# A change to a kernel

A Trainium2 kernel in raw Bass. Each change is traced through the code before it is run; then its result is given, and at the end why.

## The inputs

From the reference program:

~~~python
kernel_name = 'mk_metaformer_d4_conv_nhwc256_r2_9624d7'
~~~

The reference program's inputs, by name, type and shape:

~~~text
x: float32 [8, 32, 32, 128]
L0_conv_w1: float32 [128, 16]
L0_conv_b1: float32 [16]
L0_conv_w2: float32 [16, 128]
L0_conv_b2: float32 [128]
L0_conv_gamma: float32 [128]
L0_conv_beta: float32 [128]
L0_conv_moving_mean: float32 [128]
L0_conv_moving_var: float32 [128]
L0_ffn_gate_w: float32 [128, 8]
L0_ffn_gate_b: float32 [8]
L0_ffn_w1: float32 [8, 128, 512]
L0_ffn_b1: float32 [8, 512]
L0_ffn_w2: float32 [8, 512, 128]
L0_ffn_b2: float32 [8, 128]
L1_conv_W1: float32 [128, 32]
L1_conv_b1: float32 [32]
L1_conv_W2: float32 [32, 72]
L1_conv_b2: float32 [72]
L1_ffn_Wg: float32 [128, 8]
L1_ffn_bg: float32 [8]
L1_ffn_W1: float32 [8, 128, 512]
L1_ffn_b1: float32 [8, 512]
L1_ffn_W2: float32 [8, 512, 128]
L1_ffn_b2: float32 [8, 128]
L2_conv_base_weight: float32 [128, 128]
L2_conv_spline_weight: float32 [128, 128, 9]
L2_conv_spline_scaler: float32 [128, 128]
L2_conv_bn_base_gamma: float32 [128]
L2_conv_bn_base_beta: float32 [128]
L2_conv_bn_base_mean: float32 [128]
L2_conv_bn_base_var: float32 [128]
L2_conv_bn_spline_gamma: float32 [128]
L2_conv_bn_spline_beta: float32 [128]
L2_conv_bn_spline_mean: float32 [128]
L2_conv_bn_spline_var: float32 [128]
L2_ffn_gate_w: float32 [128, 8]
L2_ffn_gate_b: float32 [8]
L2_ffn_W1: float32 [8, 128, 256]
L2_ffn_b1: float32 [8, 256]
L2_ffn_W2: float32 [8, 256, 128]
L2_ffn_b2: float32 [8, 128]
L3_conv_W: float32 [128, 128]
L3_ffn_gate_w: float32 [128, 16]
L3_ffn_gate_b: float32 [16]
L3_ffn_w1: float32 [16, 128, 256]
L3_ffn_w2: float32 [16, 128, 256]
L3_ffn_w3: float32 [16, 256, 128]
~~~

## The kernel

This version passes the check below. Parts that the changes do not touch are left out, as marked.

~~~python
from contextlib import ExitStack
import numpy as np
import concourse.bass as bass
from concourse import mybir
ALU = mybir.AluOpType
ACT = mybir.ActivationFunctionType
AX = mybir.AxisListType
F32 = mybir.dt.float32
BF16 = mybir.dt.bfloat16
I32 = mybir.dt.int32
P = 128
C = 128
B, HH, WW = 8, 32, 32
IMG = HH * WW
N = B * IMG
NT = N // P
TPB = IMG // P
BANK = 512
# ... lines 19 to 32 left out
        self.base = 0
class Chain:
    def __init__(self, eng, sem, before):
        self.eng, self.sem, self.before, self.n = eng, sem, before, 0
    def note(self, ins):
        self.n += 1
        ins.then_inc(self.sem.h, 1)
    def settle(self):
        self.eng.wait_ge(self.sem.h, self.before + self.n)
    def link(self, ins):
        self.note(ins)
        self.settle()
def past(i, k):
    return not isinstance(i, int) or i >= k
# ... lines 47 to 63 left out
def spelled_out(n, unroll, body):
    for i in range(n):
        body(i, i % unroll)
class Core:
    def __init__(self, nc, ctx, ins, out):
        self.nc, self.ctx, self.ins, self.out = nc, ctx, ins, out
        self.sems = {}
        def sb(name, shape, dt=F32):
            return ctx.enter_context(nc.sbuf_tensor(name, shape, dt))
        self.sb = sb
        self.x = sb("residual", [P, NT, C])
        self.ch = sb("channel_major", [P, B * 34 * 34])
        self.rows0 = sb("rows_first_choice", [P, NT, ROW])
        self.rows1 = sb("rows_second_choice", [P, NT, ROW])
        self.wts = sb("expert_weights", [P, 12288])
        self.ps = ctx.enter_context(nc.psum_tensor("psum", [P, 8, BANK], F32))
        self.xn = self.flat(self.rows0)[:, 0:N].rearrange("p (t c) -> p t c", c=C)
        self.mixed = self.flat(self.rows1)[:, 0:N]
        self.ident = sb("identity", [P, P])
# ... lines 83 to 93 left out
        self.eps3, self.eps5, self.eps6, self.eps7 = (self.eps[:, j:j + 1] for j in range(4))
# ... lines 95 to 104 left out
    def flat(t):
        return t[:].rearrange("p t c -> p (t c)")
    def sem(self, name):
        if name not in self.sems:
            self.sems[name] = Sem(self.ctx.enter_context(self.nc.semaphore(name)))
        return self.sems[name]
    def advance(self, **counts):
        for name, n in counts.items():
            self.sems[name].base += n
def constants(k):
    nc = k.nc
    s_set = k.sem("const_set")
    s_made = k.sem("const_made")
    s_x = k.sem("x_loaded")
    x_dram = k.ins["x"].rearrange("b h w c -> (b h w) c").rearrange("(t p) c -> p t c", p=P)
    with ExitStack() as ctx, nc.Block() as block:
# ... lines 121 to 134 left out
        def _(dve):
            dve.memset(k.ident[:], 0.0).then_inc(s_set.h, 1)
# ... lines 137 to 148 left out
        def _(pool):
            pool.wait_ge(s_set.h, 4)
            pool.affine_select(out=k.ident[:], in_=k.ident[:], compare_op=ALU.not_equal, fill=1.0, base=0,
# ... lines 152 to 160 left out
            pool.iota(k.token_id[:], pattern=[[2 * P, NT], [1, 2]], base=0, channel_multiplier=2).then_inc(s_made.h, 1)
            pool.iota(k.token_id1[:], pattern=[[P, NT]], base=0, channel_multiplier=1)
    k.advance(const_set=5, const_made=8, x_loaded=16 * (B + 2))
STAT_OPS = 6
def finish_stats(dve, k, ch, tiles=slice(0, NT)):
    mean, var4, spare = k.mean[:, tiles], k.var4[:, tiles], k.rstd[:, tiles]
    def col(j):
        return k.stats[:, tiles, j]
    ch.note(dve.tensor_tensor(mean, col(1), col(4), ALU.add))
    ch.note(dve.tensor_tensor(var4, col(1), col(4), ALU.subtract))
    ch.note(dve.tensor_tensor(spare, col(2), col(5), ALU.add))
    ch.settle()
    ch.note(dve.tensor_scalar(mean, mean, 0.5, None, ALU.mult))
    ch.link(dve.tensor_tensor(var4, var4, var4, ALU.mult))
    ch.link(dve.scalar_tensor_tensor(out=var4, in0=spare, scalar=4.0 / C, in1=var4, op0=ALU.mult, op1=ALU.add))
# ... lines 176 to 185 stand in the diff
    def when(name, n):
# ... lines 187 to 207 stand in the diff
            for b in range(B):
                ch = Chain(dve, s["norm_step"], s["norm_step"].base + b * per)
                tiles = slice(b * TPB, (b + 1) * TPB)
# ... lines 211 to 219 stand in the diff
            ch.settle()
            finish_stats(dve, k, ch)
            dve.wait_ge(*when("root_ready", 1))
            dve.reciprocal(k.rstd[:], k.rstd[:]).then_inc(s["rstd_ready"].h, 1)
            dve.wait_ge(*when("rstd_ready", 1))
            dve.scalar_tensor_tensor(out=k.var4[:], in0=k.mean[:], scalar=-1.0, in1=k.rstd[:], op0=ALU.mult,
                                     op1=ALU.mult).then_inc(s["rstd_ready"].h, 1)
# ... lines 227 to 241 stand in the diff
                    bank, at = 2 * (b % 2) + t // 4, (t % 4) * P
                    ins = pe.transpose(k.ps[:, bank, at:at + P], k.xn[:, b * TPB + t, :], k.ident[:])
                ins.then_inc(s["turned"].h, 1)
        @block.scalar
        def _(act):
            act.wait_ge(*when("norm_step", B * per + STAT_OPS))
            act.activation(k.rstd[:], k.var4[:], ACT.Sqrt, bias=k.eps6, scale=0.25).then_inc(s["root_ready"].h, 1)
            act.wait_ge(*when("rstd_ready", 2))
# ... lines 250 to 259 stand in the diff
                if padded:
                    ins = act.activation(ch4[:, b, 1:33, 1:33], turned.rearrange("p a (h w) -> p (a h) w", w=WW), ACT.Copy)
                else:
                    ins = act.activation(k.ch[:, b * IMG:(b + 1) * IMG], turned.rearrange("p a n -> p (a n)"), ACT.Copy)
                ins.then_inc(s["turned_copied"].h, 1)
            normalise(0)
            for b in range(B):
# ... lines 267 to 276 stand in the diff
        k.advance(border_cleared=1)
def ffn_inputs(k, layer):
    i = k.ins
    if layer == 0:
        return i["L0_ffn_gate_w"], i["L0_ffn_gate_b"], i["L0_ffn_w1"], i["L0_ffn_b1"], i["L0_ffn_w2"], i["L0_ffn_b2"]
    if layer == 1:
        return i["L1_ffn_Wg"], i["L1_ffn_bg"], i["L1_ffn_W1"], i["L1_ffn_b1"], i["L1_ffn_W2"], i["L1_ffn_b2"]
    if layer == 2:
        return i["L2_ffn_gate_w"], i["L2_ffn_gate_b"], i["L2_ffn_W1"], i["L2_ffn_b1"], i["L2_ffn_W2"], i["L2_ffn_b2"]
    return i["L3_ffn_gate_w"], i["L3_ffn_gate_b"], i["L3_ffn_w1"], i["L3_ffn_w2"], i["L3_ffn_w3"], None
ROUTE_STATS = 1 + TPB + STAT_OPS
class Router:
    BANK_A, BANK_B = 6, 7
    def __init__(self, k, layer, ctx, mixed, mixed_ready, room=None):
        nc, f = k.nc, FFN[layer]
        self.k, self.nc, self.layer, self.f = k, nc, layer, f
        self.mixed, self.mixed_ready = mixed, mixed_ready
        self.E, self.K = E, K = f["E"], f["K"]
        self.T = N * K // P + E
# ... lines 296 to 301 left out
        self.s = {n: k.sem(n) for n in names}
        taken = 0
        def sb(name, shape, dt=F32):
            nonlocal taken
            size = int(np.prod(shape[1:]))
            if room is None or dt == BF16 or taken + size > room.shape[1]:
                return ctx.enter_context(nc.sbuf_tensor(f"{name}_{layer}", shape, dt))[:]
            view = room[:, taken:taken + size]
            taken += size
            view = view if dt == F32 else view.bitcast(dt)
            if len(shape) == 2:
                return view
            letters = "abc"[:len(shape) - 1]
            return view.rearrange(f"p ({' '.join(letters)}) -> p {' '.join(letters)}",
                                  **{x: n for x, n in zip(letters, shape[1:])})
        self.gw = sb("gate_w", [P, E])
        self.gb = sb("gate_b", [P, E])
        self.turned = sb("turned_rows", [P, IMG])
# ... lines 320 to 335 left out
        self.ntf = sb("tiles", [P, 3, E])
        self.plan = self.turned[:, 0:3 * 144].rearrange("p (a n) -> p a n", a=3)
        self.rows = [k.rows0, k.rows1]
    def when(self, name, n):
        return self.s[name].h, self.s[name].base + n
# ... lines 341 to 349 left out
    def load_weights(self, sp):
        for dst, src in expert_weight_loads(self.k, self.layer):
            sp.dma_start(dst, src).then_inc(self.s["weights_loaded"].h, 16)
    def turn_back(self, pe, b):
        sem, n = self.mixed_ready(b)
        pe.wait_ge(sem.h, n)
# ... lines 356 to 358 left out
        for t in range(TPB):
            bank, at = (self.BANK_A, self.BANK_B)[t // 4], (t % 4) * P
            ins = pe.transpose(self.k.ps[:, bank, at:at + P], mixed[:, t * P:(t + 1) * P], self.k.ident[:])
        ins.then_inc(self.s["mix_turned"].h, 1)
    def turn_rows(self, pe, b):
        pe.wait_ge(*self.when("rows_ready", b + 1))
        for t in range(TPB):
            bank, at = (self.BANK_A, self.BANK_B)[t // 4], (t % 4) * P
# ... lines 367 to 387 left out
    def reset(self, dve):
        dve.memset(self.k.counts[:], 0.0).then_inc(self.s["route_reset"].h, 1)
        dve.memset(self.msk[:], 0.0).then_inc(self.s["route_reset"].h, 1)
        dve.wait_ge(*self.when("route_reset", 2))
    def add(self, dve, b):
        k, tiles = self.k, slice(b * TPB, (b + 1) * TPB)
        ch = Chain(dve, self.s["add_step"], self.s["add_step"].base + b * ROUTE_STATS)
        dve.wait_ge(*self.when("mix_turned", b + 1))
        xs = k.x[:, tiles, :].rearrange("p t c -> p (t c)")
        both = k.ps[:, self.BANK_A:self.BANK_B + 1, :].rearrange("p a n -> p (a n)")
# ... lines 398 to 403 left out
    def norm(self, dve, b):
        k, tiles = self.k, slice(b * TPB, (b + 1) * TPB)
        dve.wait_ge(*self.when("route_root", b + 1))
        dve.reciprocal(k.rstd[:, tiles], k.rstd[:, tiles]).then_inc(self.s["route_rstd"].h, 1)
# ... lines 408 to 412 left out
        for c in range(self.K):
            src = k.token_id1[:, tiles] if self.K == 1 else k.token_id[:, tiles, c]
# ... lines 415 to 418 left out
        ch = Chain(dve, self.s["choose_step"], self.s["choose_step"].base + b * self.choose_ops)
# ... lines 420 to 442 left out
    def place(self, dve, b):
        k, E, K, f = self.k, self.E, self.K, self.f
        oh, pos, tmp, exo, wsum = self.oh, self.pos, self.tmp, self.exo, self.wsum
        tiles = slice(b * TPB, (b + 1) * TPB)
        ch = Chain(dve, self.s["place_step"], self.s["place_step"].base + b * self.place_ops)
# ... lines 448 to 470 left out
        dve.tensor_copy(k.rows0[:, tiles, C + 1], w0).then_inc(self.s["slots_ready"].h, 1)
        if K == 2:
            dve.tensor_tensor(k.rows1[:, tiles, C + 1], w0, exo[:, :, E], ALU.mult).then_inc(self.s["slots_ready"].h, 1)
# ... lines 474 to 476 left out
        ch = Chain(dve, self.s["plan_step"], self.s["plan_step"].base)
# ... lines 478 to 502 left out
    def root(self, act, b):
        k, tiles = self.k, slice(b * TPB, (b + 1) * TPB)
        act.wait_ge(*self.when("add_step", (b + 1) * ROUTE_STATS))
        act.activation(k.rstd[:, tiles], k.var4[:, tiles], ACT.Sqrt, bias=k.eps5,
                       scale=0.25).then_inc(self.s["route_root"].h, 1)
    def keep_rows(self, act, b):
        k, tiles = self.k, slice(b * TPB, (b + 1) * TPB)
# ... lines 510 to 521 left out
    def send(self, pool, b):
        K = self.K
# ... lines 524 to 563 left out
    def done(self):
        E, K = self.E, self.K
        self.k.advance(mix_turned=B, add_step=B * ROUTE_STATS, route_root=B, route_rstd=B, rows_ready=B, rows_turned=B,
                       rows_kept=B, rows_copied=B if K == 2 else 0, gate_loaded=32, logits_ready=B,
                       choose_step=B * self.choose_ops, chosen=B, exp_ready=B, ranked=B,
                       place_step=B * self.place_ops, slots_ready=K * B, rows_sent=16 * (NT * K + E), pads_ready=1,
                       plan_step=self.plan_ops, route_reset=2)
# ... lines 571 to 594 left out
def experts(k, layer):
    nc, f = k.nc, FFN[layer]
    E, K, F = f["E"], f["K"], f["F"]
    T = N * K // P + E
    J = F // P
# ... lines 600 to 605 left out
    s = {n: k.sem(n) for n in names}
    s_row = [k.sem(f"slot_rows{r}") for r in range(RING)]
    s_out = [k.sem(f"results_sent{r}") for r in range(RING)]
# ... lines 609 to 612 left out
    def when(name, n):
        return s[name].h, s[name].base + n
    with ExitStack() as ctx, nc.Block() as block:
        def sb(name, shape, dt=F32):
            return ctx.enter_context(nc.sbuf_tensor(f"{name}_{layer}", shape, dt))
# ... lines 618 to 634 left out
        def _(sp):
# ... lines 636 to 642 left out
            def load(t, u):
# ... lines 644 to 646 left out
                sp.dma_start(rt[:, u, :], k.dispatched[bass.ds(row, P), :]).then_inc(s_row[u].h, 16)
            steps(sp, T, RING, load)
        @block.tensor
        def _(pe):
            if b2 is not None:
                pe.wait_ge(*when("bias_loaded", 16 * 5))
                pe.transpose(k.ps[:, PSY, 0:E * J], brows[:], k.ident[0:E * J, 0:E * J]).then_inc(s["bias_turned"].h, 1)
                pe.wait_ge(*when("bias_kept", 1))
            pe.wait_ge(k.sem("weights_loaded").h, k.sem("weights_loaded").base + loads)
            def turn_rows(t, u):
                pe.wait_ge(s_row[u].h, s_row[u].base + (t - u) * (16 // RING) + 16)
                pe.transpose(k.ps[:, PSX + u % 2, 0:P], rt[:, u, 0:C], k.ident[:]).then_inc(s["x_turned"].h, 1)
# ... lines 659 to 688 left out
        def _(act):
            if b2 is not None:
                act.wait_ge(*when("bias_turned", 1))
                act.activation(bcol[:], k.ps[:, PSY, 0:E * J], ACT.Copy).then_inc(s["bias_kept"].h, 1)
                act.wait_ge(*when("bias_kept", 1))
            act.wait_ge(k.sem("weights_loaded").h, k.sem("weights_loaded").base + loads)
            def copy_weights(t, u):
# ... lines 696 to 698 left out
                act.activation(wc[:, u % 2, :], first[:, bass.ds(e, 1), :].rearrange("p a f -> p (a f)"),
                               ACT.Copy).then_inc(s["w_copied"].h, 1)
            def activate(t, u):
# ... lines 702 to 711 left out
                for j in range(J):
                    cols = slice(j * P, (j + 1) * P)
                    ins = act.activation(hs[:, u % HB, cols], k.ps[:, PSH + u % 2, cols], f["act"],
                                         bias=bcol[:, bass.ds(e * J + j, 1)])
# ... lines 716 to 723 left out
        def _(dve):
# ... lines 725 to 742 left out
            def scale(t, u):
# ... lines 744 to 774 left out
        def _(pool):
            last = pool.to_reg(N * K - 1)
            def send(t, u):
                pool.wait_ge(*when("y_scaled", t + 1))
                pool.indirect_dma_start(
                    out=k.returned[0:N * K, :],
                    out_offset=bass.IndirectOffsetOnAxis(ap=rt[:, u, C:C + 1].bitcast(I32), axis=0),
                    in_=ys[:, u, :], in_offset=None, bounds_check=last, oob_is_err=False).then_inc(s_out[u].h, 16)
            spelled_out(T, RING, send)
            for u in range(RING):
                pool.wait_ge(s_out[u].h, s_out[u].base + 16 * uses[u])
    k.advance(x_turned=T, x_copied=T, w_copied=T, hidden_ready=T, act_ready=T,
              y_ready=T, y_scaled=T, weights_loaded=loads)
    if gated:
        k.advance(gated_ready=T)
    if f["guard"]:
        k.advance(guard_step=7 * T)
    if b2 is not None:
        k.advance(bias_split=5, bias_loaded=16 * 5, bias_turned=1, bias_kept=1)
    for r in range(RING):
        s_row[r].base += 16 * uses[r]
        s_out[r].base += 16 * uses[r]
def load_columns(sp, sem, dst, vectors):
    for j, v in enumerate(vectors):
        sp.dma_start(dst[:, j:j + 1], v.rearrange("(c a) -> c a", a=1)).then_inc(sem.h, 16)
# ... lines 800 to 808 stand in the diff
    SIDE = 47
    slope_scale = 0.1 / LN2
    norm_scale = slope_scale * float(np.sqrt(5.0) * LN2)
    xch = k.ch[:, 0:N].rearrange("p (b n) -> p b n", b=B)
    slope = k.flat(k.rows0).rearrange("p (b n) -> p b n", b=B)[:, :, 0:IMG]
    energy = k.mixed.rearrange("p (b n) -> p b n", b=B)
    with ExitStack() as ctx, nc.Block() as block:
        def sb(name, shape, dt=F32):
            return ctx.enter_context(nc.sbuf_tensor(name, shape, dt))
        w = k.wts[:]
        pad = w[:, 0:SIDE * SIDE].rearrange("p (h w) -> p h w", w=SIDE)
        tmp = w[:, 2210:2210 + 47 * 46]
        s2 = w[:, 4372:4372 + 46 * 46].rearrange("p (h w) -> p h w", w=46)
        s4 = w[:, 6488:6488 + 44 * 44].rearrange("p (h w) -> p h w", w=44)
# ... lines 823 to 829 stand in the diff
        b1 = sb("squeeze_b", [RED, 1])
        rng = sb("range", [P, 2, B])
        rngall = sb("range_all", [P, 2, B])
        inv = sb("range_inverse", [P, B])
        lowest = sb("lowest", [P, B])
        sums = sb("slope_sums", [P, B])
        sq = sb("squeezed", [P, B])
        hid = sb("squeeze_hidden", [RED, B])
        exc = sb("excite", [P, B])
        gain = sb("gain", [P, B])
        bn = sb("bn_scale", [P, 4])
        route = Router(k, 0, ctx, lambda b: energy[:, b, :], lambda b: (s["mix_used"], s["mix_used"].base + b + 1),
                       room=w[:, 8192:10024])
        @block.sync
        def _(sp):
            load_columns(sp, s["mix_loaded"], vec, [i["L0_conv_b2"], i["L0_conv_gamma"], i["L0_conv_beta"],
                                                    i["L0_conv_moving_mean"], i["L0_conv_moving_var"]])
            sp.dma_start(w1[:], i["L0_conv_w1"]).then_inc(s["mix_loaded"].h, 16)
# ... lines 848 to 860 stand in the diff
            dve.tensor_scalar(rng[:, 1, :], rng[:, 1, :], -1.0, None, ALU.mult).then_inc(s["mix_range"].h, 1)
            dve.wait_ge(*when("mix_allmax", 1))
            ch.link(dve.tensor_tensor(inv[:], rngall[:, 0, :], rngall[:, 1, :], ALU.add))
# ... lines 864 to 898 stand in the diff
            ch.link(dve.tensor_tensor(bn[:, 2:3], bn[:, 1:2], vec[:, 3:4], ALU.mult))
            ch.link(dve.tensor_tensor(bn[:, 2:3], vec[:, 2:3], bn[:, 2:3], ALU.subtract))
# ... lines 901 to 973 stand in the diff
            act.activation(hid[:], k.ps[0:RED, 0, 0:B], ACT.Relu, bias=b1[:]).then_inc(s["mix_excite"].h, 1)
            act.wait_ge(*when("mix_mm", 2))
# ... lines 976 to 1001 stand in the diff
            for b in range(B - 1):
                route.turn_back(pe, b)
                route.turn_rows(pe, b)
                route.gate(pe, b)
                route.rank(pe, b)
            route.finish_tensor(pe)
    route.done()
def mixer_involution(k):
    nc, i = k.nc, k.ins
    RED = i["L1_conv_W1"].shape[1]
    TAPS = 9
    GROUPS = i["L1_conv_W2"].shape[1] // TAPS
    GC = C // GROUPS
    PER = 2 * TAPS
    names = ("inv_loaded", "inv_prep", "inv_bias", "inv_ones", "inv_hidden", "inv_biased", "inv_kernel", "inv_product",
             "inv_sum", "inv_stored")
    s = {n: k.sem(n) for n in names}
    loads = 16 * (4 * 2 + 2)
    def when(name, n):
        return s[name].h, s[name].base + n
    ch4 = k.ch[:].rearrange("p (b h w) -> p b h w", b=B, h=34)
    with ExitStack() as ctx, nc.Block() as block:
        def sb(name, shape, dt=F32):
            return ctx.enter_context(nc.sbuf_tensor(name, shape, dt))
        tail = slice(7 * TPB * ROW, 7 * TPB * ROW + 2 * BANK)
        hid = k.flat(k.rows0)[:, tail].rearrange("p (a n) -> p a n", a=2)
# ... lines 1028 to 1037 left out
        route = Router(k, 1, ctx, mixed, lambda b: (s["inv_stored"], s["inv_stored"].base + 2 * (b + 1)))
# ... lines 1039 to 1045 left out
        def _(sp):
            for g in range(4):
                rows = slice(RED * g, RED * (g + 1))
                sp.dma_start(w2[rows, :], i["L1_conv_W2"]).then_inc(s["inv_loaded"].h, 16)
                sp.dma_start(b1[rows, :], i["L1_conv_b1"].rearrange("(c a) -> c a", a=1)).then_inc(s["inv_loaded"].h, 16)
# ... lines 1051 to 1068 left out
        def _(pe):
# ... lines 1070 to 1076 left out
            def hidden(b, half):
                if 2 * b + half:
                    pe.wait_ge(*when("inv_biased", 2 * b + half))
                pe.matmul(k.ps[:, 0, :].rearrange("p (h w) -> p h w", w=WW), w1r[:].rearrange("p a r -> p (a r)"),
                          window(b, half, 1, 1), start=True, stop=True).then_inc(s["inv_hidden"].h, 1)
            def kernel_entries(b, n):
                half, tap = n // TAPS, n % TAPS
                if tap == 0:
                    pe.wait_ge(*when("inv_biased", 2 * b + half + 1))
                if b * PER + n >= 3:
                    pe.wait_ge(*when("inv_product", b * PER + n - 2))
                rows = slice(RED * (tap % 4), RED * (tap % 4 + 1))
                pe.matmul(k.ps[:, 1 + n % 3, :], w2x[rows, tap * P:(tap + 1) * P], hid[rows, half, :],
                          start=True, stop=True).then_inc(s["inv_kernel"].h, 1)
            def add_up(b, n):
                half, tap = n // TAPS, n % TAPS
                if tap == 0 and b:
                    pe.wait_ge(*when("inv_stored", 2 * b + half - 1))
# ... lines 1095 to 1112 left out
        def _(act):
            act.wait_ge(*when("inv_loaded", loads))
            def bias(b, half):
                act.wait_ge(*when("inv_hidden", 2 * b + half + 1))
                if b:
                    act.wait_ge(*when("inv_kernel", (b - 1) * PER + (half + 1) * TAPS))
                act.activation(hid[:, half, :], k.ps[:, 0, :], ACT.Identity, bias=b1[:]).then_inc(s["inv_biased"].h, 1)
            def store(b, half):
                act.wait_ge(*when("inv_sum", b * PER + (half + 1) * TAPS))
                act.activation(mixed(b)[:, half * BANK:(half + 1) * BANK], k.ps[:, 4 + half, :],
                               ACT.Copy).then_inc(s["inv_stored"].h, 1)
# ... lines 1124 to 1138 left out
        def _(dve):
# ... lines 1140 to 1151 left out
            for b in range(B):
                for n in range(PER):
                    half, tap = n // TAPS, n % TAPS
# ... lines 1155 to 1157 left out
                    dve.scalar_tensor_tensor(
                        out=prods[n % 3].rearrange("p (h w) -> p h w", w=WW),
                        in0=k.ps[:, 1 + n % 3, :].rearrange("p (h w) -> p h w", w=WW), scalar=b2[:, tap:tap + 1],
                        in1=window(b, half, tap // 3, tap % 3), op0=ALU.add, op1=ALU.mult).then_inc(s["inv_product"].h, 1)
# ... lines 1162 to 1164 left out
def mixer_spline(k):
# ... lines 1166 to 1171 left out
    s = {n: k.sem(n) for n in names}
    def when(name, n):
        return s[name].h, s[name].base + n
    with ExitStack() as ctx, nc.Block() as block:
        def sb(name, shape, dt=F32):
            return ctx.enter_context(nc.sbuf_tensor(name, shape, dt))
# ... lines 1178 to 1182 left out
        bn = sb("spline_bn", [P, 2, 4])
# ... lines 1184 to 1188 left out
        route = Router(k, 2, ctx, lambda b: k.ch[:, b * IMG:(b + 1) * IMG],
                       lambda b: (s["spl_bn"], s["spl_bn"].base + 2 * (b + 1)))
# ... lines 1191 to 1204 left out
        def _(dve):
# ... lines 1206 to 1226 left out
            def to_unit_range(c, u):
                if c >= 2:
                    dve.wait_ge(*when("spl_abs", KN * (c - 1)))
                dve.tensor_scalar(xu[:, u, :], k.ch[:, c * BANK:(c + 1) * BANK], rng[:, 0:1], rng[:, 2:3],
                                  ALU.subtract, ALU.mult).then_inc(s["spl_v"].h, 1)
# ... lines 1232 to 1255 left out
        def _(act):
# ... lines 1257 to 1263 left out
            def base(c, u):
# ... lines 1265 to 1267 left out
                act.activation(silu[:, u, :], k.ps[:, u, :], ACT.Silu, scale=bn[:, 0, 1:2],
                               bias=bn[:, 0, 2:3]).then_inc(s["spl_silu"].h, 1)
# ... lines 1270 to 1305 left out
def mixer_attention(k):
# ... lines 1307 to 1310 left out
    def when(name, n):
        return s[name].h, s[name].base + n
    xft = k.ch[:, 0:N]
    with ExitStack() as ctx, nc.Block() as block:
        def sb(name, shape, dt=F32):
            return ctx.enter_context(nc.sbuf_tensor(name, shape, dt))
# ... lines 1317 to 1319 left out
        def mixed(b):
            at = (b - 1) * IMG if b else N
            return k.ch[:, at:at + IMG]
        route = Router(k, 3, ctx, mixed, lambda b: (s["att_out"], s["att_out"].base + 2 * (b + 1)))
# ... lines 1324 to 1373 left out
        def _(dve):
            def norms(b):
                for t in range(b * TPB + 1, (b + 1) * TPB, 2):
                    ins = dve.scalar_tensor_tensor(out=r2_tiles[:, t // 2 % 8, :], in0=k.xn[:, t, :], scalar=1.0,
                                                   in1=k.xn[:, t, :], op0=ALU.mult, op1=ALU.mult,
                                                   accum_out=ssq[:, t:t + 1])
# ... lines 1380 to 1394 left out
            def squares(b, u):
                for h in range(2):
                    for j in range(KEYS):
                        n = h * KEYS + j
                        dve.wait_ge(*when("att_relu", b * 2 * KEYS + n + 1))
                        if past(b, 1) or n >= 2:
                            dve.wait_ge(*when("att_y", b * 2 * KEYS + n - 1))
                        dve.tensor_tensor(r2[:, n % 2, :], rel[:, n % 2, :], rel[:, n % 2, :],
                                          ALU.mult).then_inc(s["att_square"].h, 1)
                        route.vector_between(dve, b, n, 2 * KEYS)
                    dve.wait_ge(*when("att_y", b * 2 * KEYS + (h + 1) * KEYS))
                    dve.tensor_copy(mixed(b)[:, h * BANK:(h + 1) * BANK], k.ps[:, 4 + h, :]).then_inc(s["att_out"].h, 1)
# ... lines 1407 to 1410 left out
        def _(pe):
            pe.wait_ge(*when("att_loaded", 16))
            def values(b, u):
                if past(b, 2):
                    pe.wait_ge(*when("att_copied", b - 1))
                for t in range(TPB):
                    bank, at = 4 + 2 * u + t // 4, (t % 4) * P
# ... lines 1418 to 1421 left out
                for t in range(TPB):
                    bank, at = 2 * u + t // 4, (t % 4) * P
# ... lines 1424 to 1455 left out
    src = k.returned[:].rearrange("(t p k) c -> p t (k c)", p=P, k=2)
# ... lines 1457 to 1477 left out
def build(nc, ins, out, upto=99):
# ... lines 1479 to 1482 left out
        for layer in range(4):
# ... lines 1484 to 1502 left out
    arrays, ins = {}, {}
# ... lines 1504 to 1506 left out
        ins[name] = nc.dram_tensor(f"in_{name}", a.shape, F32, kind="ExternalInput").ap()
# ... lines 1508 to 1511 left out
~~~

## The check

Each version is built for the chip and then run in the instruction-level simulator with its race detector on. The run must end, and the outputs must be finite and agree with the reference within bounds. A version can fail by a data race, a semaphore race, a deadlock, NaN or inf, wrong values, a read of memory that it has not written, or a refusal by the build. The simulator fills memory that was never written with NaN and refuses most reads of bytes that still belong to an earlier tile. The race detector takes semaphore waits and drains, with what follows from them, as order. Queue order serves between TensorE's matmuls and transposes, except in the row-tile case below; on another engine it does not order a compute instruction's write after an earlier compute instruction's read, whatever the distance. It also counts as data races, when nothing orders them, two engines on one PSUM bank and 32-partition quadrant, reads included; two matmuls from different row tiles of one tiling mode into one bank and quadrant; and two Pool instructions in which different Q7 cores both read or both write the same 16 partitions, the cores being counted from each operand's start partition. A wait on an engine's compute instruction covers its earlier compute instructions. Most reads of SBUF or PSUM bytes last written under another tensor's name are refused, padding included.

## Change 1, to the kernel above

~~~diff
--- before.py
+++ after.py
@@ -176,10 +176,10 @@
 def norm_mixer(k, layer):
     nc = k.nc
     choices = FFN[layer - 1]["K"] if layer else 0
-    names = ("rows_back0", "rows_back1", "choices_added", "norm_step", "root_ready", "rstd_ready", "norm_even", "norm_odd",
+    names = ("choices_added", "norm_step", "root_ready", "rstd_ready", "norm_most", "norm_rest",
              "turned", "turned_copied", "border_cleared")
     s = {n: k.sem(n) for n in names}
-    s_back = [s["rows_back0"], s["rows_back1"]]
+    s_back = [k.sem(f"rows_back{b}") for b in range(B)]
     padded = layer == 1
     per = min(choices, 1) + TPB
     ch4 = k.ch[:].rearrange("p (b h w) -> p b h w", b=B, h=34)
@@ -187,21 +187,21 @@
         return s[name].h, s[name].base + n
     with ExitStack() as ctx, nc.Block() as block:
         if choices:
-            back = ctx.enter_context(nc.sbuf_tensor(f"back_{layer}", [P, 2, TPB, choices * C], F32))
+            size = TPB * choices * C
+            rooms = [k.wts[:, j * size:(j + 1) * size] for j in range(B - 2)]
+            rooms += [k.flat(k.rows1)[:, j * size:(j + 1) * size] for j in range(2)]
+            back = [r.rearrange("p (t c) -> p t c", t=TPB) for r in rooms]
             src = k.returned[0:N * choices, :].rearrange("(t p k) c -> p t (k c)", p=P, k=choices)
             @block.sync
             def _(sp):
                 for b in range(B):
-                    if b >= 2:
-                        sp.wait_ge(*when("norm_step", (b - 2) * per + 1))
-                    sp.dma_start(back[:, b % 2], src[:, b * TPB:(b + 1) * TPB, :]).then_inc(s_back[b % 2].h, 16)
+                    sp.dma_start(back[b], src[:, b * TPB:(b + 1) * TPB, :]).then_inc(s_back[b].h, 16)
         if choices == 2:
             @block.gpsimd
             def _(pool):
                 for b in range(B):
-                    pool.wait_ge(s_back[b % 2].h, s_back[b % 2].base + 16 * (b // 2 + 1))
-                    rows = back[:, b % 2]
-                    pool.tensor_tensor(rows[:, :, 0:C], rows[:, :, 0:C], rows[:, :, C:2 * C],
+                    pool.wait_ge(s_back[b].h, s_back[b].base + 16)
+                    pool.tensor_tensor(back[b][:, :, 0:C], back[b][:, :, 0:C], back[b][:, :, C:2 * C],
                                        ALU.add).then_inc(s["choices_added"].h, 1)
         @block.vector
         def _(dve):
@@ -211,9 +211,9 @@
                 if choices == 2:
                     dve.wait_ge(*when("choices_added", b + 1))
                 elif choices:
-                    dve.wait_ge(s_back[b % 2].h, s_back[b % 2].base + 16 * (b // 2 + 1))
+                    dve.wait_ge(s_back[b].h, s_back[b].base + 16)
                 if choices:
-                    ch.link(dve.tensor_tensor(k.x[:, tiles, :], k.x[:, tiles, :], back[:, b % 2, :, 0:C], ALU.add))
+                    ch.link(dve.tensor_tensor(k.x[:, tiles, :], k.x[:, tiles, :], back[b][:, :, 0:C], ALU.add))
                 for t in range(b * TPB, (b + 1) * TPB):
                     ch.note(dve.bn_stats(k.stats[:, t, :], k.x[:, t, :]))
             ch = Chain(dve, s["norm_step"], s["norm_step"].base + B * per)
@@ -227,15 +227,15 @@
             if padded:
                 dve.memset(k.ch[:], 0.0).then_inc(s["border_cleared"].h, 1)
             for b in range(B):
-                for t in range(b * TPB, (b + 1) * TPB, 2):
+                for t in (b * TPB + j for j in range(TPB) if j % 4 != 3):
                     ins = dve.tensor_scalar(k.xn[:, t, :], k.x[:, t, :], k.mean[:, t:t + 1], k.rstd[:, t:t + 1],
                                             ALU.subtract, ALU.mult)
-                ins.then_inc(s["norm_even"].h, 1)
+                ins.then_inc(s["norm_most"].h, 1)
         @block.tensor
         def _(pe):
             for b in range(B):
-                pe.wait_ge(*when("norm_even", b + 1))
-                pe.wait_ge(*when("norm_odd", b + 1))
+                pe.wait_ge(*when("norm_most", b + 1))
+                pe.wait_ge(*when("norm_rest", b + 1))
                 if b >= 2:
                     pe.wait_ge(*when("turned_copied", b - 1))
                 for t in range(TPB):
@@ -250,10 +250,10 @@
             if padded:
                 act.wait_ge(*when("border_cleared", 1))
             def normalise(b):
-                for t in range(b * TPB + 1, (b + 1) * TPB, 2):
+                for t in range(b * TPB + 3, (b + 1) * TPB, 4):
                     ins = act.activation(k.xn[:, t, :], k.x[:, t, :], ACT.Identity, scale=k.rstd[:, t:t + 1],
                                          bias=k.var4[:, t:t + 1])
-                ins.then_inc(s["norm_odd"].h, 1)
+                ins.then_inc(s["norm_rest"].h, 1)
             def keep(b):
                 act.wait_ge(*when("turned", b + 1))
                 turned = k.ps[:, 2 * (b % 2):2 * (b % 2) + 2, :]
@@ -267,10 +267,10 @@
                 if b + 1 < B:
                     normalise(b + 1)
                 keep(b)
-    k.advance(norm_step=B * per + STAT_OPS, root_ready=1, rstd_ready=2, norm_even=B, norm_odd=B, turned=B,
+    k.advance(norm_step=B * per + STAT_OPS, root_ready=1, rstd_ready=2, norm_most=B, norm_rest=B, turned=B,
               turned_copied=B)
-    if choices:
-        k.advance(rows_back0=16 * B // 2, rows_back1=16 * B // 2)
+    for b in range(B):
+        s_back[b].base += 16 if choices else 0
     if choices == 2:
         k.advance(choices_added=B)
     if padded:
@@ -800,9 +800,8 @@
 def mixer_fractal(k):
     nc, i = k.nc, k.ins
     RED = i["L0_conv_w1"].shape[1]
-    names = ("mix_loaded", "mix_v", "mix_range", "mix_allmax", "mix_pad", "mix_boxes", "mix_logs", "mix_pool",
-             "mix_slope", "mix_squares", "mix_energy", "mix_sq1", "mix_sq2", "mix_prep", "mix_mm", "mix_excite",
-             "mix_root", "mix_sig", "mix_sim", "mix_out", "mix_pool2", "mix_used")
+    names = ("mix_loaded", "mix_v", "mix_range", "mix_allmax", "mix_logs", "mix_contrast", "mix_squares", "mix_energy",
+             "mix_sq1", "mix_prep", "mix_mm", "mix_excite", "mix_sig", "mix_root", "mix_sim", "mix_used", "mix_minus")
     s = {n: k.sem(n) for n in names}
     def when(name, n):
         return s[name].h, s[name].base + n
@@ -823,7 +822,9 @@
         s8 = w[:, 8424:8424 + 40 * 40].rearrange("p (h w) -> p h w", w=40)
         logs = sb("logs", [P, 4, IMG])
         s16 = logs[:, 3, :].rearrange("p (h w) -> p h w", w=WW)
-        con = [w[:, 10024:11048], w[:, 11048:12072], k.ch[:, N:N + IMG]]
+        minus = sb("minus_identity", [P, P])
+        contrast = [k.ps[:, 2 * j:2 * j + 2, :].rearrange("p a n -> p (a n)") for j in range(3)]
+        sqr = [w[:, 10024:11048], w[:, 11048:12072], k.ch[:, N:N + IMG]]
         vec = sb("mix_vectors", [P, 8])
         w1 = sb("squeeze_w", [P, RED])
         w2 = sb("excite_w", [RED, P])
@@ -848,13 +849,15 @@
             sp.dma_start(w2[:], i["L0_conv_w2"]).then_inc(s["mix_loaded"].h, 16)
             sp.dma_start(b1[:], i["L0_conv_b1"].rearrange("(c a) -> c a", a=1)).then_inc(s["mix_loaded"].h, 16)
             sp.wait_ge(*when("mix_loaded", 16 * 8))
-            sp.wait_ge(*when("mix_logs", B))
+            sp.wait_ge(*when("mix_logs", 4 * B))
             route.load_gate(sp)
             route.load_weights(sp)
-        BOX = 10
+        BOX = 9
+        PRE = 7
         @block.vector
         def _(dve):
             ch = Chain(dve, s["mix_v"], s["mix_v"].base)
+            dve.tensor_scalar(minus[:], k.ident[:], -1.0, None, ALU.mult).then_inc(s["mix_minus"].h, 1)
             ch.note(dve.memset(pad, 0.0))
             ch.note(dve.tensor_reduce(rng[:, 0, :], xch, AX.X, ALU.max))
             ch.link(dve.tensor_reduce(rng[:, 1, :], xch, AX.X, ALU.min))
@@ -864,35 +867,41 @@
             ch.link(dve.tensor_scalar(inv[:], inv[:], 1e-7, None, ALU.add))
             ch.link(dve.reciprocal(inv[:], inv[:]))
             ch.link(dve.tensor_scalar(lowest[:], rngall[:, 1, :], -1.0, None, ALU.mult))
-            pre = k.fractal_pre = ch.n
-            def boxes(b, u):
-                ch = Chain(dve, s["mix_v"], s["mix_v"].base + pre + b * BOX)
-                one = bass.ds(b, 1)
-                src = xch[:, one, :].rearrange("p a (h w) -> p (a h) w", w=WW)
-                ch.link(dve.tensor_scalar(pad[:, 7:39, 7:39], src, lowest[:, one], inv[:, one], ALU.subtract, ALU.mult))
-                if past(b, 1):
-                    dve.wait_ge(*when("mix_logs", b))
+            assert ch.n == PRE
+            def make_slope(b):
+                dve.wait_ge(*when("mix_contrast", 3 * b + 2))
+                dve.tensor_scalar(slope[:, b, :], contrast[0], 3.0, None, ALU.mult).then_inc(s["mix_sim"].h, 1)
+                dve.wait_ge(*when("mix_sim", 2 * b + 1))
+                dve.scalar_tensor_tensor(out=slope[:, b, :], in0=slope[:, b, :], scalar=1.0, in1=contrast[1], op0=ALU.mult,
+                                         op1=ALU.add, accum_out=sums[:, b:b + 1]).then_inc(s["mix_sim"].h, 1)
+            for b in range(B):
+                ch = Chain(dve, s["mix_v"], s["mix_v"].base + PRE + b * BOX)
+                src = xch[:, b, :].rearrange("p (h w) -> p h w", w=WW)
+                ch.link(dve.tensor_scalar(pad[:, 7:39, 7:39], src, lowest[:, b:b + 1], inv[:, b:b + 1],
+                                          ALU.subtract, ALU.mult))
                 def double(out, src, rows, cols, shift):
                     t = tmp[:, 0:rows * (cols - shift)].rearrange("p (h w) -> p h w", h=rows)
                     ch.link(dve.tensor_tensor(t, src[:, :, 0:cols - shift], src[:, :, shift:cols], ALU.add))
-                    ins = dve.tensor_tensor(out, t[:, 0:rows - shift, :], t[:, shift:rows, :], ALU.add)
-                    ch.link(ins)
+                    ch.link(dve.tensor_tensor(out, t[:, 0:rows - shift, :], t[:, shift:rows, :], ALU.add))
+                if b:
+                    dve.wait_ge(*when("mix_logs", 4 * b - 3))
                 double(s2, pad, 47, 47, 1)
+                if b:
+                    dve.wait_ge(*when("mix_logs", 4 * b - 2))
                 double(s4, s2, 46, 46, 2)
+                if b:
+                    make_slope(b - 1)
+                    dve.wait_ge(*when("mix_logs", 4 * b - 1))
                 double(s8, s4, 44, 44, 4)
-                if past(b, 1):
-                    dve.wait_ge(*when("mix_pool", 5 * b))
+                if b:
+                    dve.wait_ge(*when("mix_contrast", 3 * b))
                 double(s16, s8, 40, 40, 8)
-                dve.wait_ge(*when("mix_pool", b * 5 + 2))
-                ch.link(dve.scalar_tensor_tensor(out=slope[:, one, :].rearrange("p a n -> p (a n)"), in0=con[0],
-                                                 scalar=3.0, in1=con[1], op0=ALU.mult, op1=ALU.add,
-                                                 accum_out=sums[:, one]))
-            spelled_out(B, 1, boxes)
+                assert ch.n == BOX
+            make_slope(B - 1)
             ch = Chain(dve, s["mix_prep"], s["mix_prep"].base)
-            dve.wait_ge(*when("mix_v", pre + B * BOX))
+            dve.wait_ge(*when("mix_sim", 2 * B))
             dve.wait_ge(*when("mix_loaded", 16 * 8))
-            ch.note(dve.tensor_scalar(sq[:], sums[:], slope_scale / IMG, None, ALU.mult))
-            dve.wait_ge(s["mix_prep"].h, s["mix_prep"].base + 1)
+            ch.link(dve.tensor_scalar(sq[:], sums[:], slope_scale / IMG, None, ALU.mult))
             dve.wait_ge(*when("mix_sq1", 1))
             ch.link(dve.reciprocal(bn[:, 1:2], bn[:, 0:1]))
             ch.link(dve.tensor_tensor(bn[:, 1:2], bn[:, 1:2], vec[:, 1:2], ALU.mult))
@@ -901,73 +910,71 @@
             ch.link(dve.tensor_scalar(bn[:, 3:4], bn[:, 1:2], slope_scale, None, ALU.mult))
             dve.wait_ge(*when("mix_excite", 2))
             ch.link(dve.tensor_tensor(gain[:], inv[:], exc[:], ALU.mult))
-            def blend(b, u):
-                one = bass.ds(b, 1)
-                at = energy[:, one, :].rearrange("p a n -> p (a n)")
-                dve.wait_ge(*when("mix_root", 2 * (b + 1)))
-                c2 = Chain(dve, s["mix_sim"], s["mix_sim"].base + b * 6)
+            route.reset(dve)
+            BLEND = 6
+            for b in range(B):
+                at, sig = energy[:, b, :], sqr[b % 2]
+                dve.wait_ge(*when("mix_root", b + 1))
+                c2 = Chain(dve, s["mix_sim"], s["mix_sim"].base + 2 * B + b * BLEND)
                 c2.link(dve.tensor_scalar(logs[:, 0, :], at, 1e-7, None, ALU.add))
                 if b:
                     route.add(dve, b - 1)
                 c2.link(dve.reciprocal(logs[:, 0, :], logs[:, 0, :]))
                 if b:
                     route.norm(dve, b - 1)
-                c2.note(dve.tensor_tensor(logs[:, 0, :], con[2], logs[:, 0, :], ALU.mult))
-                c2.link(dve.tensor_scalar(logs[:, 1, :], xch[:, b, :], lowest[:, one], gain[:, one],
+                c2.note(dve.tensor_tensor(logs[:, 0, :], slope[:, b, :], logs[:, 0, :], ALU.mult))
+                c2.link(dve.tensor_scalar(logs[:, 1, :], xch[:, b, :], lowest[:, b:b + 1], gain[:, b:b + 1],
                                           ALU.subtract, ALU.mult))
+                c2.link(dve.tensor_tensor(logs[:, 2, :], logs[:, 1, :], sig, ALU.subtract))
                 if b:
                     route.choose(dve, b - 1)
-                dve.wait_ge(*when("mix_sig", b + 1))
-                c2.link(dve.tensor_tensor(logs[:, 2, :], logs[:, 1, :], con[0], ALU.subtract))
                 c2.link(dve.tensor_tensor(logs[:, 3, :], logs[:, 0, :], logs[:, 2, :], ALU.mult))
+                assert c2.n == BLEND
+                dve.tensor_tensor(at, logs[:, 1, :], logs[:, 3, :], ALU.subtract).then_inc(s["mix_used"].h, 1)
                 if b:
                     route.place(dve, b - 1)
-                dve.tensor_tensor(at, logs[:, 1, :], logs[:, 3, :], ALU.subtract).then_inc(s["mix_used"].h, 1)
-            route.reset(dve)
-            spelled_out(B, 1, blend)
+                dve.wait_ge(*when("mix_used", b + 1))
             route.finish_vector(dve)
         @block.gpsimd
         def _(pool):
             pool.wait_ge(*when("mix_range", 1))
             pool.partition_all_reduce(rngall[:].rearrange("p a b -> p (a b)"), rng[:].rearrange("p a b -> p (a b)"), P,
                                       bass.bass_isa.ReduceOp.max).then_inc(s["mix_allmax"].h, 1)
-            def contrasts(b, u):
-                ch = Chain(pool, s["mix_pool"], s["mix_pool"].base + b * 5)
-                pool.wait_ge(*when("mix_logs", b + 1))
-                if past(b, 1):
-                    pool.wait_ge(*when("mix_squares", 4 * b))
-                L = [logs[:, j, :] for j in range(4)]
-                ch.note(pool.tensor_tensor(con[0], L[3], L[0], ALU.subtract))
-                ch.note(pool.tensor_tensor(con[1], L[2], L[1], ALU.subtract))
-                ch.note(pool.tensor_tensor(L[3], L[3], L[0], ALU.add))
-                ch.note(pool.tensor_tensor(L[2], L[2], L[1], ALU.add))
-                ch.settle()
-                ch.note(pool.tensor_tensor(con[2], L[3], L[2], ALU.subtract))
-                at = energy[:, bass.ds(b, 1), :].rearrange("p a n -> p (a n)")
+            for b in range(B):
                 c2 = Chain(pool, s["mix_energy"], s["mix_energy"].base + b * 3)
                 pool.wait_ge(*when("mix_squares", 4 * (b + 1)))
-                c2.link(pool.tensor_tensor(con[0], con[0], con[1], ALU.add))
-                c2.link(pool.tensor_tensor(con[0], con[0], con[2], ALU.add))
-                c2.link(pool.tensor_tensor(at, con[0], at, ALU.mult))
-            spelled_out(B, 1, contrasts)
+                c2.link(pool.tensor_tensor(sqr[0], sqr[0], sqr[1], ALU.add))
+                c2.link(pool.tensor_tensor(sqr[0], sqr[0], sqr[2], ALU.add))
+                c2.link(pool.tensor_tensor(energy[:, b, :], sqr[0], energy[:, b, :], ALU.mult))
             route.send_all(pool)
         @block.scalar
         def _(act):
-            def logs_of(b, u):
-                one = bass.ds(b, 1)
-                act.wait_ge(s["mix_v"].h, s["mix_v"].base + k.fractal_pre + b * BOX + BOX - 1)
-                if past(b, 1):
-                    act.wait_ge(*when("mix_pool", 5 * b))
-                for j, view in enumerate((s2[:, 7:39, 7:39], s4[:, 6:38, 6:38], s8[:, 4:36, 4:36], s16)):
-                    ins = act.activation(logs[:, j, :].rearrange("p (h w) -> p h w", w=WW), view, ACT.Ln, bias=k.eps7)
-                ins.then_inc(s["mix_logs"].h, 1)
-                act.wait_ge(*when("mix_pool", 5 * (b + 1)))
-                act.wait_ge(s["mix_v"].h, s["mix_v"].base + k.fractal_pre + (b + 1) * BOX)
-                for j, scale in ((0, 0.5 ** 0.5), (1, 0.5 ** 0.5), (2, 0.5)):
-                    act.activation(con[j], con[j], ACT.Square, scale=scale).then_inc(s["mix_squares"].h, 1)
-                act.activation(energy[:, one, :].rearrange("p a n -> p (a n)"), slope[:, one, :].rearrange("p a n -> p (a n)"), ACT.Square,
-                               scale=norm_scale).then_inc(s["mix_squares"].h, 1)
-            spelled_out(B, 1, logs_of)
+            views = (s2[:, 7:39, 7:39], s4[:, 6:38, 6:38], s8[:, 4:36, 4:36], s16)
+            def log(b, j):
+                act.wait_ge(*when("mix_v", PRE + b * BOX + 1 + 2 * (j + 1)))
+                if b and j == 0:
+                    act.wait_ge(*when("mix_contrast", 3 * b))
+                act.activation(logs[:, j, :].rearrange("p (h w) -> p h w", w=WW), views[j], ACT.Ln,
+                               bias=k.eps7).then_inc(s["mix_logs"].h, 1)
+            def squares(b):
+                if b:
+                    act.wait_ge(*when("mix_energy", 3 * b))
+                for j, scale in ((1, 0.5 ** 0.5), (0, 0.5 ** 0.5), (2, 0.5)):
+                    act.wait_ge(*when("mix_contrast", 3 * b + (1, 0, 2).index(j) + 1))
+                    act.activation(sqr[j], contrast[j], ACT.Square, scale=scale).then_inc(s["mix_squares"].h, 1)
+            def square_slope(b):
+                act.wait_ge(*when("mix_sim", 2 * (b + 1)))
+                act.activation(energy[:, b, :], slope[:, b, :], ACT.Square, scale=norm_scale).then_inc(s["mix_squares"].h, 1)
+            for b in range(B):
+                if b:
+                    squares(b - 1)
+                for j in range(3):
+                    log(b, j)
+                if b:
+                    square_slope(b - 1)
+                log(b, 3)
+            squares(B - 1)
+            square_slope(B - 1)
             act.wait_ge(*when("mix_loaded", 16 * 8))
             act.activation(bn[:, 0:1], vec[:, 4:5], ACT.Sqrt, bias=k.eps3).then_inc(s["mix_sq1"].h, 1)
             act.wait_ge(*when("mix_mm", 1))
@@ -976,26 +983,47 @@
             act.activation(exc[:], k.ps[:, 1, 0:B], ACT.Sigmoid, bias=vec[:, 0:1]).then_inc(s["mix_excite"].h, 1)
             act.wait_ge(*when("mix_energy", 3 * B))
             act.wait_ge(*when("mix_prep", 6))
-            def roots(b, u):
-                one = bass.ds(b, 1)
-                at = energy[:, one, :].rearrange("p a n -> p (a n)")
-                sl = slope[:, one, :].rearrange("p a n -> p (a n)")
-                if past(b, 1):
-                    act.wait_ge(*when("mix_used", b))
-                act.activation(at, at, ACT.Sqrt).then_inc(s["mix_root"].h, 1)
-                act.activation(con[2], sl, ACT.Square, scale=norm_scale).then_inc(s["mix_root"].h, 1)
+            def gates(b):
+                if b >= 2:
+                    act.wait_ge(*when("mix_used", b - 1))
+                act.activation(sqr[b % 2], slope[:, b, :], ACT.Sigmoid, scale=bn[:, 3:4],
+                               bias=bn[:, 2:3]).then_inc(s["mix_sig"].h, 1)
+                act.wait_ge(*when("mix_sig", 2 * b + 1))
+                act.activation(slope[:, b, :], slope[:, b, :], ACT.Square, scale=norm_scale).then_inc(s["mix_sig"].h, 1)
+                act.activation(energy[:, b, :], energy[:, b, :], ACT.Sqrt).then_inc(s["mix_root"].h, 1)
+            gates(0)
+            for b in range(B):
                 if b:
                     route.root(act, b - 1)
-                act.activation(con[0], sl, ACT.Sigmoid, scale=bn[:, 3:4], bias=bn[:, 2:3]).then_inc(s["mix_sig"].h, 1)
+                if b + 1 < B:
+                    gates(b + 1)
                 if b:
                     route.keep_rows(act, b - 1)
                     route.exp(act, b - 1)
-            spelled_out(B, 1, roots)
             route.finish_scalar(act)
         @block.tensor
         def _(pe):
+            pe.wait_ge(*when("mix_minus", 1))
+            plus = k.ident[:]
+            terms = {1: ((plus, 2), (minus[:], 1)), 0: ((plus, 3), (minus[:], 0)),
+                     2: ((plus, 3), (plus, 0), (minus[:], 2), (minus[:], 1))}
+            for b in range(B):
+                pe.wait_ge(*when("mix_logs", 4 * b + 3))
+                if b:
+                    pe.wait_ge(*when("mix_squares", 4 * b))
+                    pe.wait_ge(*when("mix_sim", 2 * b))
+                for n, (j, parts) in enumerate(terms.items()):
+                    if n == 1:
+                        pe.wait_ge(*when("mix_logs", 4 * b + 4))
+                    for half in range(2):
+                        for m, (weights, scale) in enumerate(parts):
+                            ins = pe.matmul(k.ps[:, 2 * j + half, :], weights,
+                                            logs[:, scale, half * BANK:(half + 1) * BANK],
+                                            start=(m == 0), stop=(m == len(parts) - 1))
+                    ins.then_inc(s["mix_contrast"].h, 1)
             pe.wait_ge(*when("mix_loaded", 16 * 8))
             pe.wait_ge(*when("mix_prep", 1))
+            pe.wait_ge(*when("mix_squares", 4 * B))
             pe.matmul(k.ps[0:RED, 0, 0:B], w1[:], sq[:], start=True, stop=True).then_inc(s["mix_mm"].h, 1)
             pe.wait_ge(*when("mix_excite", 1))
             pe.matmul(k.ps[:, 1, 0:B], w2[:], hid[:], start=True, stop=True).then_inc(s["mix_mm"].h, 1)
~~~

### Trace

1. Hunks in order.
   - norm_mixer names: `rows_back0..7` replace two semaphores, and `norm_even/odd` become `norm_most/rest`.
   - Row return: the `back` tensor goes. Six rooms in `k.wts` and two in `k.rows1` replace it, and the DMA waits go with it.
   - Pool and DVE index `back[b]`.
   - The normalise split becomes 6 tiles on DVE and 2 on ACT. Advances follow.
   - mixer_fractal: new names, `minus` [P,P], `contrast` in PSUM banks 0-5, `sqr` in place of `con`.
   - DVE: `BOX = 9`, `PRE = 7`, `make_slope`, reordered blend. Pool: contrasts gone, energy kept. ACT: `log`, `squares`, `square_slope`, `gates`. PE: identity matmuls build the contrasts.

2. Rooms. With choices 2, `size` = 8*2*128 = 2048. Six rooms end at 12288, exactly the width of `wts`. Rooms 6 and 7 take columns 0-4095 of `rows1`, which holds at least 64*130 elements, since column `C + 1` is used. `k.xn` lies in `rows0`, so it does not meet them. With choices 1, `size` is 1024. The DMA for each b writes its own room, so the removed `norm_step` wait has nothing left to guard. The previous users of `wts` and `rows1` are in earlier blocks, and the next weight load is in the mixer's own block.

3. Row semaphores. Each `s_back[b]` receives 16 once, and the waiters ask for `base + 16`. The advance adds 16 if `choices`, else 0. This agrees for every b.

4. Tile split. For b = 0, DVE takes 0,1,2,4,5,6 and ACT takes range(3, 8, 4) = 3,7. Together that is 8 tiles. For b = 7 the ACT tiles are 59 and 63. PE waits for both counts at b + 1, so every tile is covered.

5. PRE and BOX. The printed lines of the prelude note the memset and max, then link min, sum, add, reciprocal and lowest: 7. Per image there is 1 pad step plus 4 doublings of 2, so 9. `log(b, j)` waits for `PRE + 9b + 1 + 2(j+1)`: for b = 0 that is 10, 12, 14, 16, the ends of s2, s4, s8 and s16.

6. Contrast algebra on PE. j=1 gives L2-L1, j=0 gives L3-L0, j=2 gives L3+L0-L2-L1, as the removed Pool lines did. Each output is [128, 512] fp32, one bank. Each half opens its own bank with `start=(m == 0)`, so no open group is cleared by another. `minus` is covered by `mix_minus` 1.

7. Can the logs be overwritten too early? `log(b,0)` waits for `mix_contrast` 3b, and DVE's write of `s16` waits for `3 * b` too. All matmuls of b-1 are done by then.

8. Can PE overwrite contrasts still being read? At trip b it waits for `mix_squares` 4b (all three ACT squares of b-1) and `mix_sim` 2b (both DVE reads of b-1). For b = 3 those are 12 and 6. PE against each reader is ordered.

9. What about the two readers against each other? Contrast 0 sits in banks 0-1 and contrast 1 in banks 2-3.
   - DVE: `dve.wait_ge(*when("mix_contrast", 3 * b + 2))`, then `dve.tensor_scalar(slope[:, b, :], contrast[0], 3.0, ...)`, and after `mix_sim` 2b+1 a read of `contrast[1]`.
   - ACT: in `squares(b)`, j=1 waits for `mix_contrast` 3b+1 and j=0 waits for 3b+2; each then reads `contrast[j]`.
   For b = 0 the DVE read of banks 0-1 and the ACT square of banks 0-1 are both released by `mix_contrast` reaching 2. The Trainium skill's PSUM page says that ScalarE and VectorE reading one bank and quadrant at once raise a collision, reads against reads included.

10. Is there an indirect order, ACT before DVE? Trip 1 on DVE waits before `make_slope(0)` for `mix_logs` 1 and then 2, i.e. `log(0,0)` and `log(0,1)`. `mix_contrast` 2 carries `mix_logs` 4, which is `log(0,3)`. On ACT, `squares(0)` comes after `log(0,3)`. No wait on `mix_squares` stands on DVE, and PE's wait for `mix_squares` 4b at b = 0 is skipped. Nothing covers the squares.

11. Is there an order DVE before ACT? `squares(0)` waits only for `mix_contrast` 1, 2, 3 (`if b:` skips `mix_energy`). PE issues those increments without waiting on DVE's slope of the same image. ACT's `mix_sim` wait is in `square_slope`, after `squares`. The `mix_v` waits of `log(1,*)` also come later in ACT's queue. No order exists in this direction either.

12. Middle trip, b = 3. DVE trip 4 waits for `mix_logs` 13 and 14 and `mix_contrast` 11. ACT's `squares(3)` waits for `mix_energy` 9 and `mix_contrast` 10, 11, 12. `mix_energy` 9 rests on `mix_squares` 12, the slope of image 2. That orders image 2 only.
    For the last image, `make_slope(7)` waits for `mix_contrast` 23 and `squares(7)` for 22, 23, 24: the same gap, so the pair is open on all eight images. Contrast 1 has it as well, between ACT's j=1 square and DVE's second read.

13. Deadlock check. `make_slope(b-1)` needs logs 4b and squares 4(b-1), both issued by ACT ahead of `log(b,0)`. `log(b,2)` needs the s8 doubling, which follows `make_slope(b-1)` and does not need `log(b,2)`. Pool's energy for b-1 needs `square_slope(b-1)`, whose own wait is for `mix_sim` 2b. The chain moves forward.

14. Operand rules. The `scalar_tensor_tensor` has one PSUM input and one SBUF input. ACT reads PSUM and writes SBUF. Pool touches only `sqr` and `energy`, both SBUF. `minus` adds 512 bytes per partition; the total cannot be formed with allocations left out.

15. Blend. `gates(b)` writes `sqr[b % 2]` after `mix_used` b-1, which follows DVE's read of that gate at b-2. `mix_root` b+1 covers ACT's earlier Sigmoid and Square for b. The squeeze matmuls into banks 0 and 1 wait for `mix_squares` 32, and `mix_prep` 1 follows `mix_sim` 16. These close.

16. Weighing. The counts, lifetimes and progress hold, and no build refusal is visible in the printed lines. What stays open is steps 9-12: ACT and DVE read the same PSUM banks in the same quadrants, with no path of waits either way, and the same increment releases both for contrast 0. The check counts reads of one bank by two engines as a data race. The forecast is a data race in the first mixer, at image 0.

Verdict before the run: it fails with a data race (chance of passing: 5 in 100).

### Result

The version failed with a data race.

~~~text
PsumBankConflict: PSUM bank conflict (core 0): DVE READ(psum) and the earlier Activation READ(psum) both use PSUM bank 0, partitions 0-31, and nothing orders them: the earlier instruction is Activation instruction #31 and engine DVE is only synchronized with Activation instructions through #29.
Prior Instruction I-1725 : ACT Activation wait:S[mix_contrast]>=2 out=[dt.float32@expert_weights_set+10024:[[12288, 128], [1, 1024]]] in=[dt.float32@psum_set:[[4096, 128], [1, 1024]], 0, 0.7071067811865476, 0] func=ActivationFunctionType.Square  update:S[mix_squares]++1
Current Instruction I-443 : DVE TensorScalarPtr wait:S[mix_contrast]>=2 out=[dt.float32@rows_first_choice_set:[[8320, 128], [1, 1024]]] in=[dt.float32@psum_set:[[4096, 128], [1, 1024]], 3] op0=AluOpType.mult reverse0=False op1=AluOpType.bypass reverse1=False apply_transpose=False is_tensor_scalar_addr=False is_scalar_tensor_tensor=False is_tensor_tensor_scan=False negate_second_output=False  update:S[mix_sim]++1
~~~

## Trying a fix

Steps 9 to 12 found this: the message's Activation #31 is the j=0 Square and I-443 is the 3.0 multiply in `make_slope`, both released at `mix_contrast` 2. DVE knows Activation only through #29, `log(0,3)`. A repair must put DVE's reads after both squares, for every image.

~~~diff
--- before.py
+++ after.py
@@ -870,5 +870,5 @@
             assert ch.n == PRE
             def make_slope(b):
-                dve.wait_ge(*when("mix_contrast", 3 * b + 2))
+                dve.wait_ge(*when("mix_squares", 4 * b + 2))
                 dve.tensor_scalar(slope[:, b, :], contrast[0], 3.0, None, ALU.mult).then_inc(s["mix_sim"].h, 1)
                 dve.wait_ge(*when("mix_sim", 2 * b + 1))
~~~

Count 4b+2 is reached by the j=1 and j=0 squares of image b, the j=0 one itself after `mix_contrast` 3b+2, so PE's data stays covered. The next image's squares follow PE's wait for `mix_sim`. Progress holds: `squares(b)` needs `mix_energy` 3b and PE's contrasts, which rest only on the slope of b-1. The remaining risk is a later fault that the first stop hid, in the blend or left-out router lines. Chance of passing: 85 in 100.

The patched version passed the check.

The run confirms that waiting for both squares closes the race, here and at `contrast[1]`; the patched version was not run on a chip. The patch cures the fault and gives up the overlap of DVE's slope reads with those squares. "A repair must" is too strong: squares after DVE's reads would also serve. "Which rest only on the slope of b-1" is false: PE also waits for `mix_logs` and `mix_squares`.

## Why change 1 failed

The rule comes from the check and the PSUM page: two engines may not share a bank and quadrant unordered, reads included. Before the change these contrasts lay in `con`, in SBUF, and ACT squared them only after waiting for `mix_v` at `(b + 1) * BOX`, which covered DVE's read.

A chip would be harmed when the reads overlap: the PSUM page measured ScalarE-read against VectorE-read raising `PSUM_COLLISION` with wrong data. This kernel on a chip: not run.

The trace in hindsight. The forecast was right, and steps 9 to 12 decided it. Step 14's claim that Pool touches only `sqr` and `energy` overlooks its reduce of `rng` into `rngall`, which are SBUF too, and the work of `route.send_all(pool)`, whose lines are left out. Step 12's open pair on `contrast[1]` is not named by the message; the patched version's wait covers it as well. Step 13's progress and step 15's blend counts were not tested by the failing run; the patched version's pass agrees with both, with DVE's wait now on `mix_squares`. Step 2 took the width of `rows1` from an index, as `ROW` is left out; the message's row of 8320 elements for `rows0`, which has the same shape, bears it out.

To carry over. When a change lets ScalarE and VectorE both access one PSUM bank and quadrant, reads included, look for a path of waits, direct or through another engine, that orders the two accesses. Where there is none, a producer increment that releases both leaves them free to meet on the bank.
